# A change to a kernel

A Trainium2 kernel in raw Bass. Each change is traced through the code before it is run; then its result is given, and at the end why.

## The inputs

The reference program's inputs, by name, type and shape:

~~~text
L0_attn_x: float32 [2, 1024, 128]
L0_attn_Wq: float32 [128, 128]
L0_attn_Wk: float32 [128, 128]
L0_attn_Wv: float32 [128, 128]
L0_attn_Wo: float32 [128, 128]
L0_attn_W_down_kv: float32 [128, 32]
L0_attn_W_up_k: float32 [32, 128]
L0_attn_W_up_v: float32 [32, 128]
L0_ffn_router_w: float32 [128, 8]
L0_ffn_w1: float32 [8, 128, 512]
L0_ffn_w2: float32 [8, 512, 128]
L1_attn_attn_norm_w: float32 [128]
L1_attn_Wq: float32 [128, 1024]
L1_attn_Wk: float32 [128, 1024]
L1_attn_Wv: float32 [128, 1024]
L1_attn_Wo: float32 [1024, 128]
L1_attn_attn_out_norm_w: float32 [128]
L1_attn_mlp_norm_w: float32 [128]
L1_attn_Wgate: float32 [128, 512]
L1_attn_Wup: float32 [128, 512]
L1_attn_Wdown: float32 [512, 128]
L1_ffn_router_w: float32 [8, 128]
L1_ffn_wg: float32 [8, 128, 512]
L1_ffn_wu: float32 [8, 128, 512]
L1_ffn_wd: float32 [8, 512, 128]
~~~

## The kernel

This version passes the check below. Parts that the changes do not touch are left out, as marked.

~~~python
from contextlib import ExitStack
import numpy as np
import concourse.bass as bass
from concourse import mybir
ALU = mybir.AluOpType
ACT = mybir.ActivationFunctionType
AX = mybir.AxisListType.X
F32 = mybir.dt.float32
BF16 = mybir.dt.bfloat16
I32 = mybir.dt.int32
P = 128
B, S, D = 2, 1024, 128
T = B * S
NT = T // P
SB = S // P
EPS = 1e-5
H0, HD = 16, 8
GH = 4
# ... lines 19 to 21 left out
CLAMP = 10000.0
# ... lines 23 to 27 left out
def load_stack(sp, dram, stack, group, half, loaded):
    for a in range(NPART):
        sp.dma_start(stack[a * NPART * HD:(a + 1) * NPART * HD, half, 0, :, :],
                     dram["parts"][0, half, group, a, :, :, :].unsqueeze(0).to_broadcast([NPART, HD, GH, S])
                     ).then_inc(loaded, 16)
    keys = dram["parts"][1, half, group, :, :, :, :].rearrange("k r h t -> (k r) h t")
    sp.dma_start(stack[0:KR, half, 1, :, :], keys.unsqueeze(0).to_broadcast([NPART, NPART * HD, GH, S])).then_inc(loaded, 16)
def host_constants():
    i = np.arange(S, dtype=np.float32)
    p = np.arange(P)
    c = np.float32(-DECAY)
    ramp = np.stack([np.exp(c * i), np.exp(-c * i)]).astype(np.float32)
    u = np.arange(2 * S - P)[None, :] - (S - P) - p[:, None]
    bound = (np.float32(CLAMP) * np.exp(-c * u.astype(np.float32))).astype(np.float32)
    rest = np.where(u > 0, np.exp(2 * c * u.astype(np.float32)), 1.0).astype(np.float32)
    ident = np.eye(P, dtype=np.float32)
    before = (p[:, None] < p[None, :]).astype(np.float32)
    return {
        "c_ramp": np.ascontiguousarray(np.broadcast_to(ramp[None], (P, 2, S))),
        "c_bound": bound, "c_rest": rest, "c_ident": ident, "c_before": before,
# ... lines 48 to 54 stand in the diff
        sb, ps, sem = tools(nc, ctx)
        wq, wk, wv = (sb(n, [P, D]) for n in ("wq", "wk", "wv"))
        wd, wu = sb("wd", [P, LAT]), sb("wu", [LAT, 2, D])
        wkv, wkv_t, l_t = sb("wkv", [P, D]), sb("wkv_t", [P, D]), sb("l_t", [LAT, P])
        w_qk, w_val = sb("w_qk", [P, 2, D]), sb("w_val", [P, D])
        ramp = sb("ramp", [P, 2, S])
        raw = sb("raw", [P, 2, T])
        full = sb("full", [P, 2, T])
        left = sb("left", [P, 2, T])
        parts = sb("parts", [P, 4, NPART, T], BF16)
        ones, extent, limits = sb("ones", [P, 1]), sb("extent", [P, 4]), sb("limits", [1, 8])
        bank = [ps(f"setup{i}", [P, 512]) for i in range(8)]
# ... lines 67 to 75 left out
        x_tok, x_t, ident, v_src = mem["x_tok"], mem["x_t"], mem["ident"], mem["v_src"]
        block = ctx.enter_context(nc.Block())
# ... lines 78 to 81 left out
        def _(sp):
            sp.dma_start(ident[:, :], io["c_ident"]).then_inc(x_in[0], 16)
# ... lines 84 to 180 left out
        def _(pool):
            pool.memset(stack0[64:96, :, 1, :, :].bitcast(F32), TWO_ONES).then_inc(rows_set, 1)
# ... lines 183 to 233 left out
def tools(nc, ctx, last=False):
# ... lines 235 to 241 left out
    def sb(name, shape, dt=F32):
        return ctx.enter_context(nc.sbuf_tensor(f"{name}_{stage}", shape, dt))
    def ps(name, shape, dt=F32):
        return ctx.enter_context(nc.psum_tensor(f"{name}_{stage}", shape, dt))
    def sem(name):
        taken.append(ctx.enter_context(nc.semaphore(f"{name}_{stage}")))
        return taken[-1]
# ... lines 249 to 260 left out
def attention_scores(nc, mem, dram):
    with ExitStack() as ctx:
        sb, ps, sem = tools(nc, ctx)
        NU = SB * GH + SB // 2
        HALF = S // 2
        NA = SB * GH * 2
# ... lines 267 to 271 left out
        top = sb("top", [P, 2, GH, SB, 2])
# ... lines 273 to 282 left out
        rest, ident, v_src, o_src = mem["rest"], mem["ident"], mem["v_src"], mem["o_src"]
# ... lines 284 to 291 left out
        scored, exped, masked, mask_late = sem("scored"), sem("exped"), sem("masked"), sem("mask_late")
        weighted, o_copied, o_turned, o_inv, o_done = sem("weighted"), sem("o_copied"), sem("o_turned"), sem("o_inv"), sem("o_done")
        block = ctx.enter_context(nc.Block())
# ... lines 295 to 609 left out
def attention_general(nc, mem, dram, io):
    with ExitStack() as ctx:
        sb, ps, sem = tools(nc, ctx)
        queries, keys = sb("queries", [P, S], BF16), sb("keys", [P, S], BF16)
        bound, low, rest = sb("bound", [P, 2 * S - P]), sb("low", [P, 2 * S - P]), mem["rest"]
        raw, clean, number = sb("raw", [P, S]), sb("clean", [P, S]), sb("number", [P, S], I32)
        prob, prob_t = sb("prob", [P, S]), sb("prob_t", [P, S])
        top, neg, denom, inv = (sb(n, [P, 1]) for n in ("top", "neg", "denom", "inv"))
        score, turned_ps, out_ps = ps("score", [P, S]), ps("turned", [P, S]), ps("out", [P, HD])
        loaded, tables, set_up, scored, steps, maxed, exped, turned, t_copied, weighted, done = (
            sem(n) for n in ("loaded", "tables", "set_up", "scored", "steps", "maxed", "exped", "turned", "t_copied",
                             "weighted", "done"))
        ident, v_src, o_src = mem["ident"], mem["v_src"], mem["o_src"]
        passed = sem("passed")
        block = ctx.enter_context(nc.Block())
# ... lines 625 to 639 left out
        def _(sp):
            with general(sp):
                sp.dma_start(bound[:, :], io["c_bound"]).then_inc(tables, 16)
                sp.wait_ge(tables, 16)
                with sp.Fori(0, NG) as g:
                  with sp.Fori(0, GH) as h:
                    hold(sp, done, g * (GH * SB) + h * SB + 1)
                    for a in range(NPART):
                        sp.dma_start(queries[a * NPART * HD:(a + 1) * NPART * HD, :],
                                     parts[0, 0, g, a, :, h, :].unsqueeze(0).to_broadcast([NPART, HD, S])).then_inc(loaded, 16)
                    sp.dma_start(keys[0:KR, :], parts[1, 0, g, :, :, h, :].rearrange("k r t -> (k r) t")
                                 .unsqueeze(0).to_broadcast([NPART, NPART * HD, S])).then_inc(loaded, 16)
# ... lines 652 to 674 left out
        def _(act):
            def body(g, h, shift, n):
                hold(act, maxed, n + 1)
                act.activation(prob[:, :], clean[:, :], ACT.Exp, bias=neg[:, 0:1], accum_out=denom[:, 0:1]).then_inc(exped, 1)
            with general(act):
                head_tiles(act, body)
        @block.vector
        def _(dve):
            def body(g, h, shift, n):
                base = n * STEPS
                def step(k, ins):
                    ins.then_inc(steps, 1)
                    hold(dve, steps, base + k)
                hold(dve, scored, n + 1)
                dve.tensor_copy(raw[:, :], score[:, :]).then_inc(steps, 1)
                def at(table):
# ... lines 691 to 699 left out
                dve.tensor_scalar(neg[:, :], top[:, :], -1.0, None, ALU.mult).then_inc(maxed, 1)
# ... lines 701 to 705 left out
                dve.tensor_scalar(o_heads[:, g, h, (SB - 1) - shift, :], out_ps[:, :], inv[:, 0:1], None, ALU.mult).then_inc(done, 1)
            with general(dve):
                dve.wait_ge(tables, 16)
                dve.tensor_scalar(low[:, :], bound[:, :], -1.0, None, ALU.mult).then_inc(set_up, 1)
                dve.wait_ge(set_up, 1)
                dve.sem_inc(done, 1)
                head_tiles(dve, body)
class Steps:
    def __init__(self, eng, semaphore):
        self.eng, self.semaphore, self.done = eng, semaphore, 0
    def __call__(self, *instructions):
# ... lines 717 to 719 left out
        self.eng.wait_ge(self.semaphore, self.done)
def statistics(dve, mem, step, tiles):
    step(*[dve.bn_stats(mem["stats"][:, t, :], mem["y"][:, t, :]) for t in tiles])
    step(*[dve.bn_aggr(mem["mv"][:, t, :], mem["stats"][:, t, :]) for t in tiles])
def attention_output(nc, mem, io):
    with ExitStack() as ctx:
        sb, ps, sem = tools(nc, ctx)
        wo, a_t = sb("wo", [P, D]), sb("a_t", [P, 2, 512])
        o_tok, ordered = sb("o_tok", [P, NT, D]), sem("ordered")
        turned_ps = [ps(f"turned_ps{i}", [P, 512]) for i in range(2)]
        out_ps = [ps(f"attn_ps{i}", [P, 512]) for i in range(2)]
        loaded, turned, copied, projected, added = (sem(n) for n in ("wo_in", "turned", "copied", "projected", "added"))
        stat_steps = sem("stat_steps")
        ident, o_src, x, y = mem["ident"], mem["o_src"], mem["x_tok"], mem["y"]
        block = ctx.enter_context(nc.Block())
# ... lines 735 to 742 stand in the diff
            for c in range(NT // 4 + 1):
                if c < NT // 4:
                    pe.wait_ge(ordered, c + 1)
                    if c >= 2:
                        pe.wait_ge(copied, c - 1)
                    for k in range(4):
                        last = pe.transpose(turned_ps[c % 2][:, k * P:(k + 1) * P], o_tok[:, 4 * c + k, :], ident[:, :])
                    last.then_inc(turned, 1)
                if c:
                    n = c - 1
                    pe.wait_ge(copied, n + 1)
                    if n >= 2:
                        pe.wait_ge(added, n - 1)
# ... lines 756 to 760 left out
        def _(act):
            for c in range(NT // 4):
                act.wait_ge(turned, c + 1)
                if c >= 2:
                    act.wait_ge(projected, c - 1)
                act.copy(a_t[:, c % 2, :], turned_ps[c % 2][:, :]).then_inc(copied, 1)
        @block.vector
        def _(dve):
# ... lines 769 to 773 left out
            for c in range(NT // 4):
                dve.wait_ge(projected, c + 1)
                dve.tensor_tensor(y[:, 4 * c:4 * c + 4, :], x[:, 4 * c:4 * c + 4, :],
                                  out_ps[c % 2][:, :].rearrange("p (t d) -> p t d", d=D), ALU.add).then_inc(added, 1)
                dve.wait_ge(added, c + 1)
                statistics(dve, mem, step, range(4 * c, 4 * c + 4))
def layer_norm(nc, mem, out=None, io=None, weight=None):
    with ExitStack() as ctx:
        sb, ps, sem = tools(nc, ctx)
        mv = mem["mv"]
        var, std, inv = sb("var", [P, NT]), sb("std", [P, NT]), sb("inv", [P, NT])
        bank = [ps(f"norm_ps{i}", [P, 512]) for i in range(4)]
        steps, var_in, std_in, normed = sem("ln_steps"), sem("var_in"), sem("std_in"), sem("normed")
        turned, copied, stored, w_in = sem("ln_turned"), sem("ln_copied"), sem("ln_stored"), sem("ln_w_in")
        x, y, ident = mem["x_tok"], mem["y"], mem["ident"]
# ... lines 789 to 794 left out
        block = ctx.enter_context(nc.Block())
        @block.vector
        def _(dve):
# ... lines 798 to 805 left out
            for t in range(NT):
                dve.tensor_scalar(x[:, t, :], y[:, t, :], mv[:, t, 0:1], inv[:, t:t + 1],
                                  ALU.subtract, ALU.mult).then_inc(normed, 1)
# ... lines 809 to 817 left out
        def _(act):
            act.wait_ge(var_in, 1)
            act.activation(std[:, :], var[:, :], ACT.Sqrt).then_inc(std_in, 1)
            if weight is not None:
                act.wait_ge(var_in, 2)
                act.activation(std2[:, :], mean[:, :], ACT.Sqrt).then_inc(std_in, 1)
            if out is None:
                for c in range(NT // 4):
                    act.wait_ge(turned, c + 1)
                    act.copy(target[:, c * 512:(c + 1) * 512], bank[c][:, :]).then_inc(copied, 1)
        if out is None:
            @block.tensor
            def _(pe):
                for t in range(NT):
                    pe.wait_ge(ready, t + 1)
                    last = pe.transpose(bank[t // 4][:, t % 4 * P:t % 4 * P + P], to_turn[:, t, :], ident[:, :])
                    if t % 4 == 3:
                        last.then_inc(turned, 1)
        if out is not None or weight is not None:
            @block.sync
            def _(sp):
                if weight is not None:
                    sp.dma_start(w_row[:, :], io[weight].rearrange("(a d) -> a d", a=1).to_broadcast([P, D])).then_inc(w_in, 16)
                    sp.wait_ge(w_in, 16)
                    return
                for c in range(4):
                    sp.wait_ge(normed, NT // 4 * (c + 1))
                    sp.dma_start(out.rearrange("b (t p) d -> p (b t) d", p=P)[:, 4 * c:4 * c + 4, :],
                                 x[:, 4 * c:4 * c + 4, :]).then_inc(stored, 16)
                sp.wait_ge(stored, 64)
E = 8
C0 = T // E
# ... lines 850 to 855 stand in the diff
    rows = E * cap
    table, far = mem[f"slots{layer}"], float(4 * T)
    with ExitStack() as ctx:
# ... lines 859 to 938 stand in the diff
                act.copy(rows_x[k][:, :, 0:D], x[:, :, :]).then_inc(numbered, 1)
        def wide(a):
            return a.unsqueeze(2).to_broadcast([P, NT, E])
        def tiles(a):
            return a.unsqueeze(1).to_broadcast([P, NT, E])
# ... lines 944 to 1049 stand in the diff
                for t in range(NT):
                    pool.indirect_dma_start(table[:, :], bass.IndirectOffsetOnAxis(out_index[k][:, t:t + 1], 0),
                                            rows_x[k][:, t, :], None, bounds_check=rows - 1, oob_is_err=False).then_inc(sent, 16)
            pool.wait_ge(sent, 16 * NT * K)
BITS = 30
def expert_names(layer):
    return (("w1", "w2"), ("wg", "wu", "wd"))[layer]
def load_expert_weights(sp, mem, io, layer):
    names = expert_names(layer)
    up, down, loaded = mem["up_w"], mem["down_w"], mem[f"weights_in{layer}"]
    for j, name in enumerate(names[:-1]):
        sp.dma_start(up[:, j, :, :], io[f"L{layer}_ffn_{name}"].rearrange("e d f -> d e f")).then_inc(loaded, 16)
    sp.dma_start(down[:, :, :], io[f"L{layer}_ffn_{names[-1]}"].rearrange("e (c p) d -> p (e c) d", p=P)).then_inc(loaded, 16)
def experts(nc, mem, io, layer):
    cap = (C0, C1)[layer]
    F, FC = F0, F0 // P
    ups = len(expert_names(layer)) - 1
    tiles = E * cap // P
    chunks = tiles // 4
    K = 1 + layer
    def pieces(e):
        at = e * cap
        while at < (e + 1) * cap:
            end = min((at // P + 1) * P, (e + 1) * cap)
            yield at // P, at % P, at % P + end - at
            at = end
    with ExitStack() as ctx:
        sb, ps, sem = tools(nc, ctx)
# ... lines 1078 to 1081 left out
        turn_ps = [ps(f"xturn_ps{i}", [P, 512]) for i in range(2)]
# ... lines 1083 to 1085 left out
        turned, t_copied, upped, h_in, downed, out_in = (sem(n) for n in ("xturned", "t_copied", "upped", "h_in", "downed", "out_in"))
        acted_in = sem("acted_in")
        ident = mem["ident"]
        w_up, w_down = mem["up_w"], mem["down_w"]
        table, results = mem[f"slots{layer}"], mem[f"results{layer}"]
        block = ctx.enter_context(nc.Block())
        @block.sync
        def _(sp):
            for c in range(chunks):
                sp.dma_start(rows_in[:, 4 * c:4 * c + 4, :],
                             table[4 * c * P:(4 * c + 4) * P, :].rearrange("(k p) d -> p k d", p=P)).then_inc(r_in[c], 16)
            if layer == 0:
                load_linear_weights(sp, mem, io)
            for c in range(chunks):
                sp.wait_ge(r_in[c], 16)
        @block.gpsimd
        def _(pool):
            for t in range(tiles):
                pool.wait_ge(out_in, ((t + 1) * P - 1) // cap + 1)
                pool.wait_ge(r_in[t // 4], 16)
                pool.indirect_dma_start(results[:, :], bass.IndirectOffsetOnAxis(rows_in[:, t, D:RW].bitcast(I32), 0),
                                        rows_out[:, t, :], None, bounds_check=K * T - 1, oob_is_err=False
                                        ).then_inc(mem[f"returned{layer}"], 16)
            pool.wait_ge(mem[f"returned{layer}"], 16 * tiles)
        @block.tensor
        def _(pe):
# ... lines 1112 to 1118 left out
            def up(e, c):
# ... lines 1120 to 1128 left out
            def down(e, k):
                found = list(pieces(e))
                if k < len(found):
                    tile, a, b = found[k]
                    at = tile * P + a - e * cap
# ... lines 1134 to 1168 left out
        def _(dve):
            def rows(c):
# ... lines 1171 to 1194 left out
def combine(nc, mem, io, layer):
    K = 1 + layer
    with ExitStack() as ctx:
        sb, ps, sem = tools(nc, ctx)
        got = [sb(f"got{k}", [P, NT, D]) for k in range(K)]
        loaded = [sem(f"got_in{c}") for c in range(NT // 4)]
        summed, stat_steps = sem("summed"), sem("stat_steps")
        x, y, gate = mem["x_tok"], mem["y"], mem["gate"]
        folding = weight_folding(mem, sb, ps, sem) if layer == 0 else None
        block = ctx.enter_context(nc.Block())
        @block.sync
        def _(sp):
            for c in range(NT // 4):
                for k in range(K):
                    rows = mem[f"results{layer}"][k * T + 4 * c * P:k * T + (4 * c + 4) * P, :]
                    sp.dma_start(got[k][:, 4 * c:4 * c + 4, :], rows.rearrange("(t p) d -> p t d", p=P)).then_inc(loaded[c], 16)
# ... lines 1211 to 1226 left out
            def _(pe):
                fold_weights_products(pe, mem, folding)
            @block.scalar
            def _(act):
                fold_weights_copies(act, mem, folding)
H1 = 8
NC1 = S // P
def rms_norm(nc, mem, io, weight):
    with ExitStack() as ctx:
        sb, ps, sem = tools(nc, ctx)
        w_row = sb("w_row", [P, D])
        square, mean, std, inv = (sb(n, [P, NT]) for n in ("square", "mean", "std", "inv"))
        bank = [ps(f"rms_ps{i}", [P, 512]) for i in range(4)]
        loaded, steps, var_in, std_in, normed, turned, copied = (
            sem(n) for n in ("rms_loaded", "rms_steps", "rms_var", "rms_std", "rms_normed", "rms_turned", "rms_copied"))
        y, h_tok, h_t, ident, mv = mem["y"], mem["h_tok"], mem["h_t"], mem["ident"], mem["mv"]
        block = ctx.enter_context(nc.Block())
        @block.sync
        def _(sp):
            sp.dma_start(w_row[:, :], io[weight].rearrange("(a d) -> a d", a=1).to_broadcast([P, D])).then_inc(loaded, 16)
            sp.wait_ge(loaded, 16)
        @block.vector
        def _(dve):
            step = Steps(dve, steps)
            step(dve.tensor_tensor(square[:, :], mv[:, :, 0], mv[:, :, 0], ALU.mult))
            step(dve.tensor_scalar(square[:, :], square[:, :], EPS, None, ALU.add))
            dve.tensor_tensor(mean[:, :], square[:, :], mv[:, :, 1], ALU.add).then_inc(var_in, 1)
            dve.wait_ge(std_in, 1)
            step(dve.reciprocal(inv[:, :], std[:, :]))
            dve.wait_ge(loaded, 16)
            for t in range(NT):
                dve.scalar_tensor_tensor(h_tok[:, t, :], y[:, t, :], inv[:, t:t + 1], w_row[:, :],
                                         ALU.mult, ALU.mult).then_inc(normed, 1)
        @block.scalar
        def _(act):
            act.wait_ge(var_in, 1)
            act.activation(std[:, :], mean[:, :], ACT.Sqrt).then_inc(std_in, 1)
            for c in range(NT // 4):
                act.wait_ge(turned, c + 1)
                act.copy(h_t[:, c * 512:(c + 1) * 512], bank[c][:, :]).then_inc(copied, 1)
        @block.tensor
        def _(pe):
            for t in range(NT):
                pe.wait_ge(normed, t + 1)
                last = pe.transpose(bank[t // 4][:, t % 4 * P:t % 4 * P + P], h_tok[:, t, :], ident[:, :])
                if t % 4 == 3:
                    last.then_inc(turned, 1)
def load_linear_weights(sp, mem, io):
    loaded = mem["linear_in"]
# ... lines 1276 to 1282 left out
    fold["turn_ps"] = [ps(f"wturn_ps{i}", [P, 3, P]) for i in range(2)]
# ... lines 1284 to 1289 left out
def fold_weights_products(pe, mem, fold):
    turn_ps, fold_ps, turned_w = fold["turn_ps"], fold["fold_ps"], fold["turned_w"]
# ... lines 1292 to 1308 left out
def fold_weights_copies(act, mem, fold):
    a_w, vm_w = mem["a_w"], mem["vm_w"]
    for h in range(H1 + 1):
        if h < H1:
            act.wait_ge(fold["turned"], h + 1)
            if h >= 2:
                act.wait_ge(fold["folded"], h - 1)
            act.copy(fold["turned_w"][:, h % 2, :, :], fold["turn_ps"][h % 2][:, :, :]).then_inc(fold["t_copied"], 1)
        if h:
# ... lines 1318 to 1321 left out
            act.copy(vm_w[:, g, D:2 * D], fold["fold_ps"][g % 2][:, 1, :]).then_inc(fold["f_copied"], 1)
def linear_attention(nc, mem, io):
    with ExitStack() as ctx:
        sb, ps, sem = tools(nc, ctx)
# ... lines 1326 to 1333 left out
        mean, std, inv = sb("o_mean", [P, 2, H1]), sb("o_std", [P, 2, H1]), sb("o_inv", [P, 2, H1])
        heads = sb("heads", [P, H1, D])
        total = sb("heads_sum", [P, D])
        work = [ps(f"work{i}", [P, 4, P]) for i in range(4)]
        outs = [ps(f"outs{i}", [P, 2, 2 * D]) for i in range(4)]
        loaded, set_up, staged = sem("la_loaded"), sem("la_set"), sem("staged")
        q_done, q_copied, s_done, s_copied = sem("q_done"), sem("q_copied"), sem("s_done"), sem("s_copied")
        m_done, m_copied, g_done, g_copied = sem("m_done"), sem("m_copied"), sem("g_done"), sem("g_copied")
        o_done, squared, steps, root_in, root_out, scaled, y_in = (
            sem(n) for n in ("la_o", "squared", "la_steps", "root_in", "root_out", "la_scaled", "y_in"))
        x, y, h_t, h_tok, a_w, vm_w = (mem[n] for n in ("x_tok", "y", "h_t", "h_tok", "a_w", "vm_w"))
        block = ctx.enter_context(nc.Block())
        HH = H1 // 2
        STEPS = 6
        def summed_at(n):
            return n * STEPS + 1
        @block.sync
        def _(sp):
            sp.dma_start(causal[:, :], io["c_causal"]).then_inc(loaded, 16)
            sp.dma_start(mem["w_gate"][:, :], io["L1_attn_Wgate"]).then_inc(mem["mlp_in"], 16)
# ... lines 1354 to 1359 stand in the diff
            for n in range(NT):
                c = n % 2
                if n >= 2:
                    pool.wait_ge(o_done, n - 1)
                pool.tensor_copy(chunk_t[c][:, :], h_t[:, n * P:(n + 1) * P]).then_inc(staged, 1)
                pool.tensor_copy(chunk_k[c][:, :], h_tok[:, n, :]).then_inc(staged, 1)
# ... lines 1366 to 1490 left out
def gated_mlp(nc, mem, io):
    FC = F0 // P
    with ExitStack() as ctx:
        sb, ps, sem = tools(nc, ctx)
# ... lines 1495 to 1498 left out
        upped, acted_in, h_in, downed, added = (sem(n) for n in ("m_upped", "m_acted", "m_h", "m_downed", "m_added"))
# ... lines 1500 to 1502 left out
        block = ctx.enter_context(nc.Block())
# ... lines 1504 to 1529 left out
        def _(act):
            for n in range(NB * FC):
                act.wait_ge(upped, n + 1)
                if n >= 2:
                    act.wait_ge(h_in, n - 1)
                act.activation(acted[:, n % 2, :], up_ps[n % 2][0][:, :], ACT.Silu).then_inc(acted_in, 1)
        @block.vector
        def _(dve):
            step = Steps(dve, stat_steps)
            dve.tensor_tensor(y[:, :, :], y[:, :, :], x[:, :, :], ALU.add).then_inc(around, 1)
            dve.wait_ge(around, 1)
            for b in range(NB + 1):
# ... lines 1542 to 1547 left out
                        dve.tensor_tensor(hidden[:, b % 2, c, :], acted[:, n % 2, :], up_ps[n % 2][1][:, :], ALU.mult).then_inc(h_in, 1)
                if b:
                    dve.wait_ge(downed, b)
                    dve.tensor_tensor(y[:, 4 * b - 4:4 * b, :], y[:, 4 * b - 4:4 * b, :], down_ps[(b - 1) % 2][:, :, :], ALU.add).then_inc(added, 1)
                    dve.wait_ge(added, b)
# ... lines 1553 to 1559 stand in the diff
            "clamps": sb("clamps", [1, 1], I32),
            "slots0": nc.dram_tensor("slots0", (E * C0, RW), F32, kind="Internal").ap(),
            "slots1": nc.dram_tensor("slots1", (E * C1, RW), F32, kind="Internal").ap(),
            "results0": nc.dram_tensor("results0", (T, D), F32, kind="Internal").ap(),
            "results1": nc.dram_tensor("results1", (2 * T, D), F32, kind="Internal").ap(),
# ... lines 1565 to 1572 left out
        mem.update(stats=sb("stats", [P, NT, 6]), mv=sb("mv", [P, NT, 2]))
        with ExitStack() as layer:
            sb, ps, sem = tools(nc, layer)
            mem.update(v_src=sb("v_src", [P, NG, SB, 32]), o_src=sb("o_src", [P, NG, SB, 32]), rest=sb("rest", [P, 2 * S - P]))
            with ExitStack() as scores:
                sb0, _, _ = tools(nc, scores)
                mem["stack0"] = sb0("stack0", [P, 2, 2, GH, S], BF16)
                attention_setup(nc, mem, dram, io)
                attention_scores(nc, mem, dram)
# ... lines 1582 to 1587 stand in the diff
            experts(nc, mem, io, 0)
            mem.update(a_w=sb("a_w", [P, H1, D]), vm_w=sb("vm_w", [P, H1, 2 * D]))
            combine(nc, mem, io, 0)
            mem.update(h_tok=sb("h_tok", [P, NT, D]), h_t=sb("h_t", [P, T]))
            layer_norm(nc, mem, io=io, weight="L1_attn_attn_norm_w")
            with ExitStack() as linear:
                sb, ps, sem = tools(nc, linear)
                mem.update(w_gate=sb("w_gate", [P, F0]), w_up=sb("w_up", [P, F0]), w_down=sb("w_down", [P, F0 // P, D]))
# ... lines 1596 to 1609 left out
    arrays, io = {}, {}
# ... lines 1611 to 1613 left out
        io[name] = nc.dram_tensor(f"in_{name}_dram", a.shape, _mybir.dt.from_np(a.dtype), kind="ExternalInput").ap()
# ... lines 1615 to 1618 left out
~~~

## The check

Each version is built for the chip and then run in the instruction-level simulator with its race detector on. The run must end, and the outputs must be finite and agree with the reference within bounds. A version can fail by a data race, a semaphore race, a deadlock, NaN or inf, wrong values, a read of memory that it has not written, or a refusal by the build. The simulator fills memory that was never written with NaN and refuses most reads of bytes that still belong to an earlier tile. The race detector takes semaphore waits and drains, with what follows from them, as order. Queue order serves between TensorE's matmuls and transposes, except in the row-tile case below; on another engine it does not order a compute instruction's write after an earlier compute instruction's read, whatever the distance. It also counts as data races, when nothing orders them, two engines on one PSUM bank and 32-partition quadrant, reads included; two matmuls from different row tiles of one tiling mode into one bank and quadrant; and two Pool instructions in which different Q7 cores both read or both write the same 16 partitions, the cores being counted from each operand's start partition. A wait on an engine's compute instruction covers its earlier compute instructions. Most reads of SBUF or PSUM bytes last written under another tensor's name are refused, padding included.

## Change 1, to the kernel above

~~~diff
--- before.py
+++ after.py
@@ -48,7 +48,11 @@
         "c_causal": (p[:, None] <= p[None, :]).astype(np.float32),
         "c_order": np.ascontiguousarray(np.broadcast_to(np.arange(E, 0, -1, dtype=np.float32), (P, E))),
         "c_token": (np.arange(NT, dtype=np.int32)[None, :] * P + p[:, None].astype(np.int32)),
-        "c_number": np.ascontiguousarray(np.broadcast_to(np.arange(E, dtype=np.float32), (P, E))),
+        "c_start": np.ascontiguousarray(np.broadcast_to(
+            np.arange(E, dtype=np.float32)[None, None, :] * np.array([C0, C1], np.float32)[:, None, None], (P, 2, NT, E))),
+        "c_same": (p[:, None] % E == p[None, :] % E).astype(np.float32),
+        "c_steps": np.ascontiguousarray(np.broadcast_to(
+            (np.arange(4)[None, :] << (BITS - 2 - 2 * np.arange(BITS // 2))[:, None]).astype(np.int32), (P, BITS // 2, 4))),
     }
 def attention_setup(nc, mem, dram, io):
     with ExitStack() as ctx:
@@ -735,8 +739,16 @@
         @block.sync
         def _(sp):
             sp.dma_start(wo[:, :], io["L0_attn_Wo"]).then_inc(loaded, 16)
+            load_route_constants(sp, mem, io)
+            clear_tables(sp, mem, 0)
             load_expert_weights(sp, mem, io, 0)
             sp.wait_ge(loaded, 16)
+            sp.wait_ge(mem["route_in"], ROUTE_LOADS)
+        @block.gpsimd
+        def _(pool):
+            pool.memset(mem["router0"][:, E:32], 0.0).then_inc(mem["router_set"], 1)
+            pool.memset(mem["empty"][:, :, 0:D], 0.0).then_inc(mem["empty_set"], 1)
+            pool.memset(mem["empty"][:, :, D:RW].bitcast(I32), 4 * T).then_inc(mem["empty_set"], 1)
         @block.tensor
         def _(pe):
             pe.wait_ge(loaded, 16)
@@ -850,6 +862,33 @@
 C1 = int(1.25 * T / E)
 F0 = F1 = 512
 RW = D + 1
+def route_constants(nc, mem, io, sb, sem):
+    mem.update(before_f=sb("before_f", [P, P]), same_f=sb("same_f", [P, P]), order=sb("order", [P, E]),
+               starts=sb("starts", [P, 2, NT, E]), token=sb("token", [P, NT], I32), bits=sb("bits", [P, BITS // 2, 4], I32),
+               router0=sb("router0", [P, 32]), router_e=sb("router_e", [E, D]),
+               empty=sb("empty", [P, 4, RW]))
+    mem["route_in"], mem["empty_set"] = sem("route_in"), sem("empty_set")
+    mem["cleared"] = [sem(f"cleared{i}") for i in range(2)]
+    mem["router_set"] = sem("router_set")
+def load_route_constants(sp, mem, io):
+    loaded = mem["route_in"]
+    for name, tile in (("c_before", "before_f"), ("c_same", "same_f"), ("c_order", "order"), ("c_starts", "starts"),
+                       ("c_token", "token"), ("c_steps", "bits"), ("L1_ffn_router_w", "router_e")):
+        source = io["c_start"] if name == "c_starts" else io[name]
+        sp.dma_start(mem[tile][:], source).then_inc(loaded, 16)
+    sp.dma_start(mem["router0"][:, 0:E], io["L0_ffn_router_w"]).then_inc(loaded, 16)
+ROUTE_LOADS = 8 * 16
+def clear_tables(sp, mem, layer):
+    rows, K = E * (C0, C1)[layer], 1 + layer
+    sp.wait_ge(mem["empty_set"], 2)
+    for r in range(0, rows, 4 * P):
+        sp.dma_start(mem[f"slots{layer}"][r:r + 4 * P, :].rearrange("(p k) d -> p k d", k=4),
+                     mem["empty"][:, :, :]).then_inc(mem["cleared"][layer], 16)
+    for r in range(0, K * T, 4 * P):
+        sp.dma_start(mem[f"results{layer}"][r:r + 4 * P, :].rearrange("(p k) d -> p k d", k=4),
+                     mem["empty"][:, :, 0:D]).then_inc(mem["cleared"][layer], 16)
+def clears(layer):
+    return 16 * ((E * (C0, C1)[layer] + (1 + layer) * T) // (4 * P))
 def route(nc, mem, io, layer):
     K = 1 + layer
     cap = (C0, C1)[layer]
@@ -859,80 +898,85 @@
         sb, ps, sem = tools(nc, ctx)
         def cube(name, dt=F32):
             return sb(name, [P, NT, E], dt)
-        router = sb("router", [P, E])
-        router_e = sb("router_e", [E, D])
-        before, ones = sb("before", [P, P], BF16), sb("ones", [P, P], BF16)
-        before_f = sb("before_f", [P, P])
-        order, number = sb("order", [P, E]), sb("number", [P, E])
-        logit, e_x, same, ranked, left = cube("logit"), cube("e_x"), cube("same"), cube("ranked"), cube("left")
+        router = mem["router0"] if layer == 0 else sb("router", [P, 32])
+        before, ones, alike = sb("before", [P, P], BF16), sb("ones", [P, P], BF16), sb("alike", [P, P], BF16)
+        order, starts = mem["order"], mem["starts"]
+        logit_t = sb("logit_t", [P, 512])
+        e_x, same, ranked, left = cube("e_x"), cube("same"), cube("ranked"), cube("left")
         pick = [cube(f"pick{k}") for k in range(K)]
         picked_b = cube("picked_b", BF16)
-        total, total2, place, prod = cube("total"), cube("total2"), cube("place"), cube("prod")
+        place, prod = cube("place"), cube("prod")
         kept = cube("kept")
         mx, mx2, denom, inv, prob1, prob2, tie = (sb(n, [P, NT]) for n in ("mx", "mx2", "denom", "inv", "prob1", "prob2", "tie"))
-        slot, own, is_kept, at, out_at = (sb(n, [P, NT]) for n in ("slot", "own", "is_kept", "at", "out_at"))
+        out_at = [sb(f"out_at{k}", [P, NT]) for k in range(K)]
         out_index = [sb(f"out_index{k}", [P, NT], I32) for k in range(K)]
-        gate = mem["gate"]
-        token = sb("token", [P, NT], I32)
+        gate, token = mem["gate"], mem["token"]
         rows_x = [sb(f"rows_x{k}", [P, NT, RW]) for k in range(K)]
-        empty = sb("empty", [P, 4, RW])
-        weight, above = cube("weight"), cube("above", BF16)
-        found, cand, added = sb("found", [P, E], I32), sb("cand", [P, 3, E], I32), sb("added", [P, E], I32)
-        reach, counts, holds = sb("reach", [P, 3, NT, E], BF16), sb("counts", [P, 3, E], BF16), sb("holds", [P, 3, E])
-        count, room, fit = sb("count", [P, E], BF16), sb("room", [P, E]), cube("fit")
-        logit_ps = ps("logit_ps", [P, NT, E])
-        turn_ps = ps("turn_ps", [P, 512])
-        place_ps, total_ps, count_ps = ps("place_ps", [P, NT, E]), ps("total_ps", [P, NT, E]), ps("count_ps", [P, 3, E])
-        cleared, numbered = sem("rt_cleared"), sem("rt_numbered")
-        loaded, zeroed, set_up, routed, steps, exp_in, exped = (
-            sem(n) for n in ("rt_loaded", "rt_zeroed", "rt_set", "rt_routed", "rt_steps", "rt_exp_in", "rt_exped"))
+        weight, weight_t, above = cube("weight"), sb("weight_t", [P, P]), cube("above", BF16)
+        found, cand, held = sb("found", [P, 1], I32), sb("cand", [P, 4], I32), sb("held", [P, 4])
+        reach, counts = sb("reach", [P, 3, P], BF16), sb("counts", [P, 4], BF16)
+        bound_t, fit = sb("bound_t", [P, P]), cube("fit", BF16)
+        logit_ps, turn_ps = ps("logit_ps", [P, 512]), ps("turn_ps", [P, 4, 4, 32])
+        place_ps = [ps(f"place_ps{n}", [P, NT, E]) for n in range(2)]
+        weight_ps, count_ps, bound_ps = ps("weight_ps", [P, P]), ps("count_ps", [P, 4]), ps("bound_ps", [P, NT, E])
+        numbered, tables_set = sem("rt_numbered"), sem("rt_tables")
+        routed, steps, exp_in, exped = (sem(n) for n in ("rt_routed", "rt_steps", "rt_exp_in", "rt_exped"))
         cum_in, cum_out, count_in, count_out, index_in = (
             sem(n) for n in ("cum_in", "cum_out", "count_in", "count_out", "index_in"))
+        router_in, logits_in, weight_in, weight_out, bound_in, bound_out = (
+            sem(n) for n in ("router_in", "logits_in", "weight_in", "weight_out", "bound_in", "bound_out"))
+        above_in = sem("above_in")
         sent = mem[f"sent{layer}"]
         turned = sem("rt_turned")
         x, x_t, ident = mem["x_tok"], mem["x_t"], mem["ident"]
         block = ctx.enter_context(nc.Block())
-        @block.sync
-        def _(sp):
-            sp.dma_start(before_f[:, :], io["c_before"]).then_inc(loaded, 16)
-            sp.dma_start(order[:, :], io["c_order"]).then_inc(loaded, 16)
-            sp.dma_start(number[:, :], io["c_number"]).then_inc(loaded, 16)
-            sp.dma_start(token[:, :], io["c_token"]).then_inc(loaded, 16)
-            if layer == 0:
-                sp.dma_start(router[:, :], io["L0_ffn_router_w"]).then_inc(loaded, 16)
-            else:
-                sp.dma_start(router_e[:, :], io["L1_ffn_router_w"]).then_inc(loaded, 16)
-            sp.wait_ge(set_up, 2)
-            for r in range(0, rows, 4 * P):
-                sp.dma_start(table[r:r + 4 * P, :].rearrange("(p k) d -> p k d", k=4), empty[:, :, :]).then_inc(zeroed, 16)
-            for r in range(0, K * T, 4 * P):
-                sp.dma_start(mem[f"results{layer}"][r:r + 4 * P, :].rearrange("(p k) d -> p k d", k=4),
-                             empty[:, :, 0:D]).then_inc(cleared, 16)
-            sp.wait_ge(zeroed, 16 * (rows // (4 * P)))
-            sp.wait_ge(cleared, 16 * (K * T // (4 * P)))
+        logit = turn_ps[:, :, :, 0:E].rearrange("p j c e -> p c j e")
+        def grouped(a):
+            return a.rearrange("p (c j) e -> p c j e", c=4)
         @block.tensor
         def _(pe):
-            pe.wait_ge(loaded, 80)
+            pe.wait_ge(mem["route_in"], ROUTE_LOADS)
+            pe.wait_ge(mem["router_set"], 1)
             if layer == 1:
-                pe.transpose(turn_ps[:, 0:E], router_e[:, :], ident[0:E, 0:E]).then_inc(turned, 1)
-                pe.wait_ge(steps, 1)
-            for t in range(NT):
-                last = pe.matmul(logit_ps[:, t, :], x_t[:, t * P:(t + 1) * P], router[:, :], start=True, stop=True)
+                pe.transpose(bound_ps[:, 0, :], mem["router_e"][:, :], ident[0:E, 0:E]).then_inc(turned, 1)
+                pe.wait_ge(router_in, 2)
+            for c in range(4):
+                last = pe.matmul(logit_ps[32 * c:32 * c + 32, :], router[:, :], x_t[:, c * 512:(c + 1) * 512],
+                                 start=True, stop=True)
             last.then_inc(routed, 1)
-            def cumulate(n):
-                pe.wait_ge(cum_in, n + 1)
-                pe.matmul(place_ps[:, :, :], before[:, :], picked_b[:, :, :], start=True, stop=True)
-                pe.matmul(total_ps[:, :, :], ones[:, :], picked_b[:, :, :], start=True, stop=True).then_inc(cum_out, 1)
+            pe.wait_ge(logits_in, 1)
+            for j in range(4):
+                last = pe.transpose(turn_ps[:, j, :, :], logit_t[:, j * P:(j + 1) * P], ident[:, :])
+            last.then_inc(routed, 1)
+            def cumulate(n, last):
+                pe.matmul(place_ps[n][:, :, :], before[:, :], picked_b[:, :, :], start=True, stop=False)
+                for t in range(NT - 1):
+                    done = pe.matmul(place_ps[n][:, t + 1:NT, :], ones[:, :],
+                                     picked_b[:, t, :].unsqueeze(1).to_broadcast([P, NT - 1 - t, E]),
+                                     start=False, stop=last and t == NT - 2)
+                return done
+            pe.wait_ge(tables_set, 3)
             if layer == 1:
+                pe.wait_ge(weight_in, 1)
+                pe.transpose(weight_ps[:, :], weight[:, :, :], ident[:, :]).then_inc(weight_out, 1)
                 for n in range(BITS // 2):
                     pe.wait_ge(count_in, n + 1)
-                    pe.matmul(count_ps[:, :, :], ones[:, :], counts[:, :, :], start=True, stop=True).then_inc(count_out, 1)
-                pe.wait_ge(count_in, BITS // 2 + 1)
-                pe.matmul(count_ps[:, 0, :], ones[:, :], count[:, :], start=True, stop=True).then_inc(count_out, 1)
-            for n in range(1 + layer):
-                cumulate(n)
+                    pe.matmul(count_ps[:, :], alike[:, :], counts[:, :], start=True, stop=True).then_inc(count_out, 1)
+                pe.wait_ge(bound_in, 1)
+                pe.transpose(bound_ps[:, :, :], bound_t[:, :], ident[:, :]).then_inc(bound_out, 1)
+                pe.wait_ge(cum_in, 1)
+                cumulate(0, False)
+                pe.wait_ge(above_in, 1)
+                for t in range(NT):
+                    last = pe.matmul(place_ps[0][:, :, :], ones[:, :], above[:, t, :].unsqueeze(1).to_broadcast([P, NT, E]),
+                                     start=False, stop=(t == NT - 1))
+                last.then_inc(cum_out, 1)
+            pe.wait_ge(cum_in, 1 + layer)
+            cumulate(layer, True).then_inc(cum_out, 1)
         @block.scalar
         def _(act):
+            act.wait_ge(routed, 1)
+            act.copy(logit_t[:, :], logit_ps[:, :]).then_inc(logits_in, 1)
             act.wait_ge(exp_in, 1)
             act.activation(e_x[:, :, :], left[:, :, :], ACT.Exp).then_inc(exped, 1)
             for k in range(K):
@@ -944,106 +988,87 @@
         @block.vector
         def _(dve):
             step = Steps(dve, steps)
-            dve.wait_ge(loaded, 80)
             if layer == 1:
+                dve.memset(router[:, E:32], 0.0).then_inc(router_in, 1)
                 dve.wait_ge(turned, 1)
-                step(dve.tensor_copy(router[:, :], turn_ps[:, 0:E]))
-            dve.memset(empty[:, :, 0:D], 0.0).then_inc(set_up, 1)
-            dve.memset(empty[:, :, D:RW].bitcast(I32), 4 * T).then_inc(set_up, 1)
-            step(dve.memset(ones[:, :], 1.0), dve.tensor_copy(before[:, :], before_f[:, :]))
-            dve.wait_ge(routed, 1)
-            step(dve.tensor_copy(logit[:, :, :], logit_ps[:, :, :]))
-            step(dve.tensor_reduce(mx[:, :], logit[:, :, :], AX, ALU.max))
-            dve.tensor_tensor(left[:, :, :], logit[:, :, :], wide(mx[:, :]), ALU.subtract).then_inc(exp_in, 1)
+                dve.tensor_copy(router[:, 0:E], bound_ps[:, 0, :]).then_inc(router_in, 1)
+            dve.wait_ge(routed, 2)
+            step(dve.tensor_reduce(mx[:, :], logit, AX, ALU.max))
+            dve.tensor_tensor(grouped(left), logit, wide(mx[:, :]).rearrange("p (c j) e -> p c j e", c=4),
+                              ALU.subtract).then_inc(exp_in, 1)
             dve.wait_ge(exped, 1)
             step(dve.tensor_reduce(denom[:, :], e_x[:, :, :], AX, ALU.add), dve.tensor_reduce(mx[:, :], e_x[:, :, :], AX, ALU.max))
-            step(dve.reciprocal(inv[:, :], denom[:, :]))
-            step(dve.tensor_tensor(prob1[:, :], mx[:, :], inv[:, :], ALU.mult))
-            def first_of(values, top, to):
-                step(dve.tensor_tensor(same[:, :, :], values, wide(top), ALU.is_equal))
+            def first_of(values, top, to, also=()):
+                step(dve.tensor_tensor(same[:, :, :], values, wide(top), ALU.is_equal), *also)
                 step(dve.tensor_tensor(ranked[:, :, :], same[:, :, :], tiles(order[:, :]), ALU.mult))
                 step(dve.tensor_reduce(tie[:, :], ranked[:, :, :], AX, ALU.max))
                 step(dve.tensor_tensor(to[:, :, :], ranked[:, :, :], wide(tie[:, :]), ALU.is_equal))
-            first_of(e_x[:, :, :], mx[:, :], pick[0])
+            first_of(e_x[:, :, :], mx[:, :], pick[0], [dve.reciprocal(inv[:, :], denom[:, :])])
             if layer == 1:
-                step(dve.scalar_tensor_tensor(left[:, :, :], pick[0][:, :, :], -2.0, e_x[:, :, :], ALU.mult, ALU.add))
+                step(dve.scalar_tensor_tensor(left[:, :, :], pick[0][:, :, :], -2.0, e_x[:, :, :], ALU.mult, ALU.add),
+                     dve.tensor_tensor(prob1[:, :], mx[:, :], inv[:, :], ALU.mult))
                 step(dve.tensor_reduce(mx2[:, :], left[:, :, :], AX, ALU.max))
-                first_of(left[:, :, :], mx2[:, :], pick[1])
-                step(dve.tensor_tensor(prob2[:, :], mx2[:, :], inv[:, :], ALU.mult))
+                first_of(left[:, :, :], mx2[:, :], pick[1], [dve.tensor_tensor(prob2[:, :], mx2[:, :], inv[:, :], ALU.mult)])
                 step(dve.tensor_tensor(denom[:, :], prob1[:, :], prob2[:, :], ALU.add))
-                step(dve.tensor_scalar(denom[:, :], denom[:, :], 1e-6, None, ALU.add))
+                step(dve.tensor_scalar(denom[:, :], denom[:, :], 1e-6, None, ALU.add),
+                     dve.tensor_tensor(same[:, :, :], pick[0][:, :, :], pick[1][:, :, :], ALU.add))
                 step(dve.reciprocal(inv[:, :], denom[:, :]))
                 step(dve.tensor_tensor(prob1[:, :], prob1[:, :], inv[:, :], ALU.mult),
                      dve.tensor_tensor(prob2[:, :], prob2[:, :], inv[:, :], ALU.mult))
                 step(dve.tensor_tensor(prod[:, :, :], pick[0][:, :, :], wide(prob1[:, :]), ALU.mult),
-                     dve.tensor_tensor(left[:, :, :], pick[1][:, :, :], wide(prob2[:, :]), ALU.mult),
-                     dve.tensor_tensor(same[:, :, :], pick[0][:, :, :], pick[1][:, :, :], ALU.add))
+                     dve.tensor_tensor(left[:, :, :], pick[1][:, :, :], wide(prob2[:, :]), ALU.mult))
                 step(dve.tensor_tensor(weight[:, :, :], prod[:, :, :], left[:, :, :], ALU.add))
                 step(dve.scalar_tensor_tensor(weight[:, :, :], same[:, :, :], -1.0, weight[:, :, :], ALU.add, ALU.add))
-                step(dve.memset(found[:, :], 0))
+                dve.sem_inc(weight_in, 1)
+                step(dve.memset(found[:, :], 0), dve.memset(counts[:, 0:1], float(P)))
+                dve.wait_ge(weight_out, 1)
+                step(dve.tensor_copy(weight_t[:, :], weight_ps[:, :]))
                 for n in range(BITS // 2):
-                    low = BITS - 2 - 2 * n
-                    step(*[dve.tensor_scalar(cand[:, k, :], found[:, :], (k + 1) << low, None, ALU.bitwise_or)
-                           for k in range(3)])
-                    step(dve.tensor_tensor(
-                        reach[:, :, :, :], weight[:, :, :].unsqueeze(1).to_broadcast([P, 3, NT, E]),
-                        cand[:, :, :].bitcast(F32).unsqueeze(2).to_broadcast([P, 3, NT, E]), ALU.is_ge))
-                    with nc.allow_low_precision(reason="counts up to NT are exact"):
-                        dve.tensor_reduce(counts[:, :, :], reach[:, :, :, :].rearrange("p c t e -> p c e t"),
-                                          AX, ALU.add).then_inc(count_in, 1)
+                    step(dve.tensor_tensor(cand[:, :], found[:, :].to_broadcast([P, 4]), mem["bits"][:, n, :], ALU.bitwise_or))
+                    with nc.allow_low_precision(reason="counts up to P are exact"):
+                        for k in range(1, 4):
+                            last = dve.tensor_scalar(reach[:, k - 1, :], weight_t[:, :], cand[:, k:k + 1].bitcast(F32), None,
+                                                     ALU.is_ge, ALU.add, accum_out=counts[:, k:k + 1])
+                    last.then_inc(count_in, 1)
                     dve.wait_ge(count_out, n + 1)
-                    step(dve.tensor_scalar(holds[:, :, :], count_ps[:, :, :], float(cap), float(1 << low),
-                                           ALU.is_ge, ALU.mult))
-                    with nc.allow_low_precision(reason="up to three times a power of two is exact"):
-                        step(dve.tensor_reduce(added[:, :], holds[:, :, :].rearrange("p c e -> p e c"), AX, ALU.add))
-                    step(dve.tensor_tensor(found[:, :], found[:, :], added[:, :], ALU.bitwise_or))
-                bound = found[:, :].bitcast(F32)
-                step(dve.tensor_tensor(above[:, :, :], weight[:, :, :], tiles(bound), ALU.is_gt),
-                     dve.tensor_tensor(picked_b[:, :, :], weight[:, :, :], tiles(bound), ALU.is_equal))
-                with nc.allow_low_precision(reason="counts up to NT are exact"):
-                    dve.tensor_reduce(count[:, :], above[:, :, :].rearrange("p t e -> p e t"), AX, ALU.add).then_inc(count_in, 1)
-                dve.wait_ge(count_out, BITS // 2 + 1)
-                step(dve.tensor_scalar(room[:, :], count_ps[:, 0, :], -1.0, float(cap), ALU.mult, ALU.add))
+                    step(dve.scalar_tensor_tensor(held[:, :], count_ps[:, :], float(cap), cand[:, :].bitcast(F32),
+                                                  ALU.is_ge, ALU.mult))
+                    step(dve.tensor_reduce(found[:, :].bitcast(F32), held[:, :], AX, ALU.max))
+                dve.tensor_copy(bound_t[:, :], found[:, :].bitcast(F32).to_broadcast([P, P])).then_inc(bound_in, 1)
+                dve.wait_ge(bound_out, 1)
+                dve.tensor_tensor(picked_b[:, :, :], weight[:, :, :], bound_ps[:, :, :], ALU.is_equal).then_inc(cum_in, 1)
+                dve.tensor_tensor(above[:, :, :], weight[:, :, :], bound_ps[:, :, :], ALU.is_gt).then_inc(above_in, 1)
+                dve.wait_ge(cum_out, 1)
+                dve.wait_ge(cum_in, 1)
+                dve.wait_ge(above_in, 1)
+                step(dve.scalar_tensor_tensor(fit[:, :, :], place_ps[0][:, :, :], float(cap), picked_b[:, :, :], ALU.is_lt, ALU.mult))
+                step(dve.tensor_tensor(picked_b[:, :, :], fit[:, :, :], above[:, :, :], ALU.add))
+                dve.sem_inc(cum_in, 1)
+                step(dve.scalar_tensor_tensor(kept[:, :, :], picked_b[:, :, :], -far, starts[:, 1, :, :], ALU.mult, ALU.add))
+                dve.wait_ge(cum_out, 2)
+                step(dve.tensor_tensor(place[:, :, :], kept[:, :, :], place_ps[1][:, :, :], ALU.add))
             else:
-                step(dve.tensor_copy(picked_b[:, :, :], pick[0][:, :, :]))
-            def earlier(n):
-                dve.sem_inc(cum_in, 1)
-                dve.wait_ge(cum_out, n + 1)
-                step(dve.memset(total[:, 0, :], 0.0), dve.tensor_copy(total[:, 1:NT, :], total_ps[:, 0:NT - 1, :]))
-                a, b, d = total, total2, 1
-                while d < NT:
-                    step(dve.tensor_tensor(b[:, d:NT, :], a[:, d:NT, :], a[:, 0:NT - d, :], ALU.add),
-                         dve.tensor_copy(b[:, 0:d, :], a[:, 0:d, :]))
-                    a, b, d = b, a, 2 * d
-                step(dve.tensor_tensor(place[:, :, :], a[:, :, :], place_ps[:, :, :], ALU.add))
-            earlier(0)
-            if layer == 1:
-                step(dve.tensor_tensor(fit[:, :, :], place[:, :, :], tiles(room[:, :]), ALU.is_lt))
-                step(dve.tensor_tensor(fit[:, :, :], fit[:, :, :], picked_b[:, :, :], ALU.mult))
-                step(dve.tensor_tensor(kept[:, :, :], fit[:, :, :], above[:, :, :], ALU.add))
-                step(dve.tensor_copy(picked_b[:, :, :], kept[:, :, :]))
-                earlier(1)
+                dve.tensor_copy(picked_b[:, :, :], pick[0][:, :, :]).then_inc(cum_in, 1)
+                step(dve.tensor_tensor(prob1[:, :], mx[:, :], inv[:, :], ALU.mult))
+                dve.wait_ge(cum_out, 1)
+                step(dve.tensor_scalar(kept[:, :, :], place_ps[0][:, :, :], float(cap), -far, ALU.is_lt, ALU.mult),
+                     dve.tensor_tensor(place[:, :, :], place_ps[0][:, :, :], starts[:, 0, :, :], ALU.add))
+                step(dve.tensor_tensor(place[:, :, :], place[:, :, :], kept[:, :, :], ALU.add))
             for k in range(K):
                 step(dve.tensor_tensor(prod[:, :, :], pick[k][:, :, :], place[:, :, :], ALU.mult))
-                step(dve.tensor_reduce(slot[:, :], prod[:, :, :], AX, ALU.add))
-                step(dve.tensor_tensor(prod[:, :, :], pick[k][:, :, :], tiles(number[:, :]), ALU.mult))
-                step(dve.tensor_reduce(own[:, :], prod[:, :, :], AX, ALU.add))
-                if layer == 0:
-                    step(dve.tensor_scalar(is_kept[:, :], slot[:, :], float(cap), None, ALU.is_lt))
-                else:
-                    step(dve.tensor_tensor(prod[:, :, :], pick[k][:, :, :], kept[:, :, :], ALU.mult))
-                    step(dve.tensor_reduce(is_kept[:, :], prod[:, :, :], AX, ALU.add))
-                step(dve.tensor_scalar(slot[:, :], slot[:, :], float(cap - 1), None, ALU.min))
-                step(dve.scalar_tensor_tensor(at[:, :], own[:, :], float(cap), slot[:, :], ALU.mult, ALU.add))
-                step(dve.tensor_scalar(out_at[:, :], is_kept[:, :], -far, far, ALU.mult, ALU.add))
-                step(dve.tensor_tensor(out_at[:, :], out_at[:, :], at[:, :], ALU.add))
-                step(dve.tensor_copy(out_index[k][:, :], out_at[:, :]),
-                     dve.tensor_scalar(rows_x[k][:, :, D].bitcast(I32), token[:, :], k * T, None, ALU.add),
-                     dve.tensor_tensor(gate[:, k, :], (prob1, prob2)[k][:, :], is_kept[:, :], ALU.mult))
-                dve.sem_inc(index_in, 1)
+                step(dve.tensor_reduce(out_at[k][:, :], prod[:, :, :], AX, ALU.add))
+                dve.tensor_scalar(out_index[k][:, :], out_at[k][:, :], far, None, ALU.add).then_inc(index_in, 1)
+            for k in range(K):
+                dve.scalar_tensor_tensor(gate[:, k, :], out_at[k][:, :], 0.0, (prob1, prob2)[k][:, :], ALU.is_lt, ALU.mult)
         @block.gpsimd
         def _(pool):
-            pool.wait_ge(zeroed, 16 * (rows // (4 * P)))
+            pool.memset(ones[:, :], 1.0).then_inc(tables_set, 1)
+            pool.tensor_copy(before[:, :], mem["before_f"][:, :]).then_inc(tables_set, 1)
+            pool.tensor_copy(alike[:, :], mem["same_f"][:, :]).then_inc(tables_set, 1)
+            for k in range(K):
+                pool.tensor_scalar(rows_x[k][:, :, D].bitcast(I32), token[:, :], k * T, None, ALU.add).then_inc(tables_set, 1)
+            pool.wait_ge(mem["cleared"][layer], clears(layer))
+            pool.wait_ge(tables_set, 3 + K)
             for k in range(K):
                 pool.wait_ge(index_in, k + 1)
                 pool.wait_ge(numbered, k + 1)
@@ -1354,6 +1379,7 @@
             sp.dma_start(mem["w_up"][:, :], io["L1_attn_Wup"]).then_inc(mem["mlp_in"], 16)
             sp.dma_start(mem["w_down"][:, :, :], io["L1_attn_Wdown"].rearrange("(c p) d -> p c d", p=P)).then_inc(mem["mlp_in"], 16)
             load_expert_weights(sp, mem, io, 1)
+            clear_tables(sp, mem, 1)
             sp.wait_ge(loaded, 16)
         @block.gpsimd
         def _(pool):
@@ -1553,7 +1579,8 @@
                     statistics(dve, mem, step, range(4 * b - 4, 4 * b))
 def two_layers(nc, io, out):
     with ExitStack() as ctx:
-        sb, ps, sem = tools(nc, ctx, last=True)
+        sb, ps, keep = tools(nc, ctx, last=True)
+        sem = keep
         mem = {
             "x_tok": sb("x_tok", [P, NT, D]), "x_t": sb("x_t", [P, T]), "ident": sb("ident", [P, P]),
             "y": sb("y", [P, NT, D]), "gate": sb("gate", [P, 2, NT]),
@@ -1582,6 +1609,7 @@
                 attention_general(nc, mem, dram, io)
             mem.update(up_w=sb("up_w", [P, 2, E, F0]), down_w=sb("down_w", [P, E * F0 // P, D]))
             mem.update({f"w_{n}": sb(f"w_{n}", [P, H1, P]) for n in "qkvo"}, norm_w=sb("norm_w", [P, 1]))
+            route_constants(nc, mem, io, sb, keep)
             attention_output(nc, mem, io)
             layer_norm(nc, mem)
             route(nc, mem, io, 0)
~~~

### Trace

1. The hunks, in order.
   - `host_constants`: `c_number` goes; `c_start` (P,2,NT,E), `c_same` (P,P) and `c_steps` (P,15,4) int32 come.
   - `attention_output`: sync loads route constants, clears slots0/results0 and waits `route_in`; a gpsimd block does three memsets on `router0` and `empty`.
   - New helpers: `route_constants`, `load_route_constants`, `clear_tables`, `clears`.
   - `route`, PE and Activation: swapped logit product, transposes, `cumulate` accumulating in `place_ps[n]`, new count product, `bound_ps`.
   - `route`, DVE: 4-way search on [P,4], slots from `starts`, gate from the sign of `out_at`.
   - `route`, Pool: makes `ones`, `before`, `alike` and the token column; waits `cleared`.
   - `linear_attention`: `clear_tables(sp, mem, 1)`. `two_layers`: `keep`, and a call of `route_constants`.

2. Constants. (1,1,8) times (2,1,1) gives (2,1,8), which broadcasts to (P,2,16,8), so `starts[:, l, t, e]` = e*cap. `c_steps[n,k]` = k << (28-2n), so n=0 gives k<<28 and n=14 gives k<<0. The loop issues seven loads and `router0` is the eighth: 128 = `ROUTE_LOADS`. The load writes `router0[:, 0:E]` and Pool's memset writes `[:, E:32]`, disjoint bytes.

3. Clearing. Could a scatter overtake a clear? Layer 0: rows 2048 give 4 DMAs and T=2048 gives 4, so 8*16 = 128; `clears(0)` = 16*(4096//512) = 128. Layer 1: cap 320, rows 2560 give 5 and 4096 gives 8, so 208; `clears(1)` = 16*13 = 208. Sync waits `empty_set` 2 before reading `empty`, which is never rewritten. Pool waits the full value before its first indirect DMA, and this covers results too, for the later `experts`. The removed `zeroed` and `cleared` waits are thus replaced. The semaphores come from `keep`, the outer context, so a stage's end does not take them away.

4. Logits. For c=0..3, `logit_ps[32c:32c+32, :]` gets 32 columns of `router` against 512 tokens. Each output lies in its own quadrant, and the Trainium skill's PSUM page makes `start` clear only the quadrants written, so four starts in one bank do not disturb each other. All use the full row span, so no row-tile conflict. All 32 router columns are written: layer 0 by DMA and `router_set`, layer 1 by memset and copy, with `router_in` 2 waited.

5. Activation waits `routed` 1, copies, increments `logits_in`; PE then transposes. Output [p,j,c,e] is token 512c+128j+p, so tile 4c+j; the view "p c j e" restores tile order. `turn_ps` is 4*4*32*4 = 2048 bytes, one bank. Is an output `mx[:, :]` of 16 elements legal for a reduction shaped [P,4,4]? The element counts and order agree; whether a builder check wants equal shapes is not printed. The subtraction next to it uses matching 4-D shapes. This stays as a residual risk.

6. PSUM size: `logit_ps`, `turn_ps`, two `place_ps`, `weight_ps`, `count_ps`, `bound_ps` are seven tensors. One bank each fits in eight. Could small ones be packed and `bound_ps` straddle a bank? The kernel's 1536-byte `wturn_ps` pair appears used as overlapping buffers between PE and Activation, which points to whole banks.

7. DVE order at the start. `left` has `exp_in`; Activation waits it; DVE waits `exped` before overwriting `mx`. In `first_of` the `also` instruction is issued before `same` but passed to the same step. Layer 0's `reciprocal` reads `denom`, already stepped. Layer 1's second reciprocal overwrites `inv` only after the `prob1` and `prob2` steps. `same` is rewritten after `ranked` has consumed it.

8. Search. Transposed row j = 8t+e, and `alike[p,q]` joins the 16 rows with equal e. `counts[:,0]` = 128, summing to 2048, so candidate 0 always holds. Other counts are at most 128, exact in bf16. Trip n=0: candidates 0, 1<<28, 2<<28, 3<<28, read as non-negative floats, whose order is the integer order. `held` is the candidate or 0, and the maximum is the largest that holds. Middle n=7 tries bits 14 and 15; n=14 tries bits 0 and 1. Weights reach at most 1.0 = 0x3F800000, below 2^30. With fewer than cap picks, `found` stays 0 and unpicked weights are -1, so neither comparison takes them.

9. Is the reuse in that loop ordered? PE's product waits `count_in` n+1, carried by the last of three reductions; a wait on a compute instruction covers its engine's earlier compute instructions, so `reach`, `cand` and all counts are finished. DVE waits `count_out` n+1, and `held`, which reads `cand` after that wait, is stepped, so the next `cand` and `counts` writes follow the reads. PE rewrites `count_ps` only at `count_in` n+2, after the stepped `held` read. `accum_out` in bf16 stands under `allow_low_precision`.

10. Bound. `bound_t` is `found` spread over 128 columns; its transpose puts `found[8t+e]` in every partition. `bound_ps` first held the turned router, whose DVE read precedes `router_in` 2. Each comparison takes one PSUM input, as the Trainium skill's PSUM page demands for VectorE.

11. `cumulate`: the first product starts all 128 columns; t=0 adds to tiles 1..15 (15 slots, broadcast 15), t=7 to 8..15 (8), t=14 to 15 (1). The bits are set in every column, so all of these add. For layer 1, sixteen products of `above[:, t, :]` over all tiles add the whole count above the bound. Then place < cap equals the removed place < room.

12. Does DVE overwrite `picked_b` under PE? It waits `cum_out` 1, on PE's last `above` product, which follows every read. It also waits `cum_in` 1 and `above_in` 1 for its own writes. After the step, `sem_inc` makes `cum_in` 2, the value PE awaits before `place_ps[1]`. Layer 0 uses `cum_in` 1 and `cum_out` 1 with `place_ps[0]`.

13. Slots, far=8192. A kept row has start+place-8192 < 0, and adding far restores the slot. A dropped one is at least 0, so its index is at least 8192, above rows-1 = 2047 or 2559, and is skipped. The gate uses the same sign. `out_at` and `out_index` are separate per k; `prod` is rewritten after its reduction is stepped.

14. Pool. `before_f`, `same_f` and `token` were waited by sync in an earlier stage. PE waits `tables_set` 3, met by the third of in-order Pool increments even if later ones follow. Pool itself waits 3+K and `numbered`, which cover column D and columns 0:D. All operands are SBUF starting at partition 0, legal for Pool and with matching cores.

15. Space: constants add about 5 KiB, `route` sheds `empty` and several cubes against a 2 KiB `logit_t`. The total cannot be formed because allocations are left out. 3-D operands to `transpose` (`weight`, `bound_ps`) are contiguous 128-element runs.

16. Weighing: no ordering or arithmetic fault is found. The riskiest access is the rewrite of `picked_b` after two groups of PE products, closed by `dve.wait_ge(cum_out, 1)`. What remains is a possible builder refusal over operand shapes or space. The forecast is a pass.

Verdict before the run: it passes the check (chance of passing: 77 in 100).

### Result

The version passed the check. It also gave the right result on a Trainium2 chip.

## Why change 1 passed

A near version failed with a data race:

~~~text
RaceCondition: Single-core race (core 0)
READ(kept_9398) without proper synchronization with prior op WRITE(kept_9398) which is DVE instruction #1691, but this READ is only synchronized with DVE instructions through #1690.
Prior Instruction I-9731 : DVE TensorScalarPtr out=[dt.float32@kept_9398_set:[[128, 128], [1, 128]]] in=[dt.bfloat16@picked_b_9398_set:[[128, 128], [1, 128]], -8192, dt.float32@starts_50_set+128:[[256, 128], [1, 128]]] op0=AluOpType.mult reverse0=False op1=AluOpType.add reverse1=False apply_transpose=False is_tensor_scalar_addr=False is_scalar_tensor_tensor=True is_tensor_tensor_scan=False negate_second_output=False 
[cut]
~~~

From that version to this one:

~~~diff
--- before.py
+++ after.py
@@ -1045,5 +1045,5 @@
                 step(dve.tensor_tensor(picked_b[:, :, :], fit[:, :, :], above[:, :, :], ALU.add))
                 dve.sem_inc(cum_in, 1)
-                dve.scalar_tensor_tensor(kept[:, :, :], picked_b[:, :, :], -far, starts[:, 1, :, :], ALU.mult, ALU.add)
+                step(dve.scalar_tensor_tensor(kept[:, :, :], picked_b[:, :, :], -far, starts[:, 1, :, :], ALU.mult, ALU.add))
                 dve.wait_ge(cum_out, 2)
                 step(dve.tensor_tensor(place[:, :, :], kept[:, :, :], place_ps[1][:, :, :], ALU.add))
~~~

The place where the near version broke is the new tail of layer 1's routing on the vector engine. `kept` is written from `picked_b` and `starts`, and two lines later `place` reads `kept` on the same engine. Between them stands only `dve.wait_ge(cum_out, 2)`. That wait covers the tensor engine's products. They depend on `dve.sem_inc(cum_in, 1)`, which is issued before the `kept` write, so it says nothing about that write.

What holds the order is the wrapper `step(dve.scalar_tensor_tensor(kept[:, :, :], ...))`: `Steps` ends in `self.eng.wait_ge(self.semaphore, self.done)`, so the engine waits for its own write before going on.

The near version drops only that wrapper. Its message names the write of `kept_9398`, DVE instruction #1691, with -8192 and `starts` as operands, and says the read is synchronized only through #1690. The reader is cut off in the message; it is likely the `place` addition, the next printed instruction that reads `kept`.

The rule comes from the message and from the Trainium skill's VectorE page: queue order and the DRAIN do not make a same-engine read after write safe. That page measured stale reads on trn2 for a tile's tail and for scalar operands. The near version on a chip: not run.

The trace in hindsight. The forecast was right. Steps 3, 9 and 12 closed the cross-engine use of `empty` and reuse of `counts`, `count_ps` and `picked_b` by named waits, and the recounts hold: 128 and 208 for the clears, 15, 8 and 1 tiles for `cumulate`. The trace did not test the write of `kept` against its read by `place`, the place where the near version broke; step 12 stops at `sem_inc`, and step 16 names `picked_b` as the riskiest access. Step 6 rested on a guess about whole banks, step 5 on an unprinted shape check and step 15 on left-out allocations. The result settles that the build accepts the 16-element output for the [P,4,4] reduction and that the space suffices.

To carry over. When a vector-engine sequence is rewritten, check every result read by a later instruction on the same engine for a wait from which its completion follows, or an explicit drain. A wait on another engine's semaphore does not count if that engine was released before the write.
